# A change to a kernel

A Trainium2 kernel in Tile for eight cores. Each change is traced through the code before it is run; then its result is given, and at the end why.

## The inputs

From the reference program:

~~~python
kernel_name = 'mk_cond_resid_d1_seqx_r4_a0b8fd'
_drawn_inputs = setup_float32
def setup_float32(seed: int=0):
    np.random.seed(seed)
    _w = jnp.asarray
    def _rec_inputs():
        import jax
        import jax.numpy as jnp
        _rk = jax.random.key(0)
        x = -0.000125 + 0.9999 * jax.random.normal(jax.random.fold_in(_rk, 1), (32, 256, 256), jnp.float32)
        _lenS = 256 - jax.random.randint(jax.random.fold_in(_rk, 7), (32,), 0, max(1, 256 // 4) + 1, jnp.int32)
        _lenS2 = 256 - jax.random.randint(jax.random.fold_in(_rk, 8), (32,), 0, max(1, 256 // 4) + 1, jnp.int32)
        cond_1024 = -0.00493535 + 1.00056 * jax.random.normal(jax.random.fold_in(_rk, 11), (32, 256), jnp.float32)
        return (x, cond_1024)
    x, cond_1024 = _rec_inputs()
    def _L0_cond_setup():
        import jax, jax.numpy as jnp
        import numpy as np
        import math
        N, T, D, H = (64, 128, 256, 256)
        key = jax.random.key(0)
        k1, k2, k3, k4 = jax.random.split(key, 4)
        x = jax.random.normal(k1, (N, T, D), dtype=jnp.float32)
        h0 = jax.random.normal(k2, (N, H), dtype=jnp.float32)
        Wx = jax.random.normal(k3, (D, 4 * H), dtype=jnp.float32) / math.sqrt(D)
        Wh = jax.random.normal(k4, (H, 4 * H), dtype=jnp.float32) / math.sqrt(H)
        b = jnp.zeros((4 * H,), dtype=jnp.float32)
        return {'x': x, 'h0': h0, 'Wx': Wx, 'Wh': Wh, 'b': b}
    _L0_cond_all = _L0_cond_setup()
    _L0_cond_in = {k: v for k, v in _L0_cond_all.items() if k in ('Wx', 'Wh', 'b')}
    del _L0_cond_all
    return {'x': x, 'cond_1024': cond_1024, 'L0_cond_Wx': _L0_cond_in['Wx'], 'L0_cond_Wh': _L0_cond_in['Wh'], 'L0_cond_b': _L0_cond_in['b']}
def setup_float32(seed=0):
    import zlib
    import numpy as np
    out = dict(_drawn_inputs(seed))
    spreads = {'L0_cond_b': (0.0, 0.1)}
    factors = {'cond_1024': 4.679}
    for name, (base, spread) in spreads.items():
        noise = np.random.default_rng([zlib.crc32(name.encode()), seed]).standard_normal(out[name].shape)
        drawn = base * np.exp(spread * noise) if base else spread * noise
        out[name] = jnp.asarray(drawn.astype(out[name].dtype))
    for name, factor in factors.items():
        out[name] = (out[name] * factor).astype(out[name].dtype)
    return out
def setup_inputs():
    return {k: jnp.asarray(v).astype(jnp.bfloat16) for k, v in setup_float32(0).items()}
~~~

## The kernel

This version passes the check below.

~~~python
from concourse import mybir
import concourse.bass as bass
from concourse.masks import make_identity
from concourse.kernels.custom_comms.operand import get_peer_info
from concourse.libnrt import PhysicalAddress
from concourse.replica_groups import logical_to_physical_core_id
BF = mybir.dt.bfloat16
F32 = mybir.dt.float32
ACT = mybir.ActivationFunctionType
ALU = mybir.AluOpType
ENG = mybir.EngineType
AX = mybir.AxisListType
T = 256
S, L, W = 17, 14, 20
Q = T - S * L
K = W + L
R = 4
KA, KB = W - 1, K - 1
TOLC, TOLH = 2.0 ** -8, 2.0 ** -5
DIRECT = 2
ONE = 4
NBK = -(-W // L)
XP = (S + NBK) * R
XB = XP - R
HC = S * R
GC = HC // 2
def input_shard_spec():
    return {
        "x": (("core_a", "core_b", "hbm"), None, None),
        "cond_1024": (("core_a", "core_b", "hbm"), None),
    }
def jof(kk):
    return (kk - W) % L
def bof(kk):
    return (kk - W) // L + NBK
def sof(kk):
    return max(0, -((kk - W + Q) // L))
CH = {"i": 0, "f": 2, "o": 4, "g": 6}
def kernel(tc, ins, outs):
    nc = tc.nc
    x, cond = ins["x"], ins["cond_1024"]
    wx_d, wh_d, b_d = ins["L0_cond_Wx"], ins["L0_cond_Wh"], ins["L0_cond_b"]
    out = outs[0]
    mm = nc.tensor.matmul
    act = nc.scalar.activation
    tt = nc.vector.tensor_tensor
    with (
        tc.sbuf_pool(name="const", bufs=1) as const,
        tc.sbuf_pool(name="work", bufs=2) as work,
        tc.psum_pool(name="psum", bufs=1) as psum,
    ):
        xsb = const.tile([XP, L, 256], BF, name="xsb")
        wx = const.tile([128, 2, 1024], BF, name="wx")
        wh = const.tile([128, 2, 1024], BF, name="wh")
        bia = const.tile([128, 128], BF, name="bia")
        nc.vector.memset(bia[:], 0.0)
        h0 = const.tile([R, 256], BF, name="h0")
        xo2 = const.tile([4 * Q, 256], BF, name="xo2")
        jps = [jof(kk) for kk in range(L)]
        j0 = jps[0]
        jv = NBK * L - Q
        xblk = x[:, T - (S + NBK - 1) * L:T, :].rearrange("w (b j) d -> b w j d", j=L)
        nc.gpsimd.dma_start(out=xsb[XB:XP, jv:L], in_=x[:, 0:L - jv, :])
        def load_x(a, b):
            nc.sync.dma_start(out=xsb[0:XB, a:b], in_=xblk[:, :, a:b])
        load_x(j0, j0 + 2)
        wxv = wx_d[:, :].rearrange("(k p) g -> p k g", p=128)
        nc.sync.dma_start(out=wx[:, :, 0:512], in_=wxv[:, :, 0:512])
        nc.sync.dma_start(out=bia[0:8], in_=b_d[:].rearrange("(m p) -> m p", p=128))
        nc.sync.dma_start(out=wx[:, :, 512:1024], in_=wxv[:, :, 512:1024])
        load_x(j0 + 2, j0 + 3)
        nc.sync.dma_start(out=wh[:], in_=wh_d[:, :].rearrange("(k p) g -> p k g", p=128))
        nc.sync.dma_start(out=h0[:], in_=cond[:, :])
        load_x(j0 + 3, L)
        if j0 > 0:
            load_x(0, j0)
        nc.sync.dma_start(out=xo2[:], in_=x[:, 0:Q, :].rearrange("w t d -> t w d"))
        zz = const.tile([128, 384], BF, name="zz")
        nc.vector.memset(zz[:], 0.0)
        warm = const.tile([128, 1], F32, name="warm")
        act(warm[:], zz[:, 0:1], ACT.Sigmoid)
        idt = const.tile([128, 128], BF, name="idt")
        make_identity(nc, idt[:])
        sel = const.tile([128, 8, 64], BF, name="sel")
        nc.gpsimd.memset(sel[:], 0.0)
        nc.gpsimd.affine_select(
            out=sel[:], in_=sel[:], compare_op=ALU.not_equal, fill=1.0, base=0,
            pattern=[[-1, 8], [0, 64]], channel_multiplier=1,
        )
        hB = [const.tile([128, 2, HC], BF, name=f"hst{u}") for u in range(2)]
        cA = const.tile([128, 2, HC], F32, name="cA")
        hS = const.tile([128, 2, HC], BF, name="hS")
        cS = const.tile([128, 2, HC], F32, name="cS")
        hX = const.tile([128, 2, Q * R], BF, name="hX")
        one = const.tile([128, 1], BF, name="one")
        good = const.tile([128, 2], BF, name="good")
        goods = const.tile([128, 8, 2], BF, name="goods")
        thr = const.tile([128, 2], F32, name="thr")
        dev = const.tile([128, 2], F32, name="dev")
        flag = const.tile([1, 1], mybir.dt.int32, name="flag")
        xT = const.tile([128, L, 2, XP], BF, name="xT")
        xwA = const.tile([128, L, 8, XP], BF, name="xw")
        bT = const.tile([128, 8, 1], F32, name="bT")
        pieces = [(HC, j, 2) for j in range(0, L - ONE, 2)] + [(HC, j, 1) for j in range(L - ONE, L)] + [(Q * R, 0, 1)]
        NP = len(pieces) - 1
        osb = [const.tile([m, n, 256], BF, name=f"osb{u}") for u, (m, j, n) in enumerate(pieces)]
        every = [const.tile([m, 8, n, 256], BF, name=f"every{u}") for u, (m, j, n) in enumerate(pieces[:NP])]
        stage = [nc.dram_tensor(f"stage{u}", [8, R, m // R, n * 256], BF) if n == 1 else None for u, (m, j, n) in enumerate(pieces)]
        land = [every[u][:] if n == 2 else stage[u][:, :, :, :] for u, (m, j, n) in enumerate(pieces)]
        nc.vector.memset(cA[:], 0.0)
        nc.vector.memset(one[:], 1.0)
        bank = {n: psum.tile([128, 512], F32, name=f"b{n}") for n in ("f0", "f1", "i0", "i1", "g", "o")}
        pb = [psum.tile([128, 512], F32, name=f"bp{b}") for b in range(2)]
        tb = pb[1][:, 4 * XP:6 * XP]
        def gv(g, n):
            b, off = (bank[f"{n}{g}"], 0) if n in "fi" else (bank[n], 2 * GC * g)
            return b[:, off:off + 2 * GC].rearrange("p (m c) -> p m c", m=2)
        def first(g, kk):
            return R * sof(kk) if g == 0 else 0
        def cols(g, kk):
            return slice(g * GC + first(g, kk), (g + 1) * GC)
        def xcols(g, kk):
            c = cols(g, kk)
            return slice(c.start + R * bof(kk), c.stop + R * bof(kk))
        px = [b[:, 0:4 * XP].rearrange("p (m q) -> p m q", m=4) for b in pb]
        def c0of(j):
            return 0 if j >= jv else R
        def prep_mm(kk, b):
            a = c0of(jof(kk))
            for m in range(4 * b, 4 * b + 4):
                for k in range(2):
                    mm(px[b][:, m % 4, a:XP], wx[:, k, m * 128:(m + 1) * 128], xT[:, jof(kk), k, a:XP], start=(k == 0), stop=(k == 1))
        def prep_ev(kk, b):
            a = c0of(jof(kk))
            dst = xwA[:, jof(kk), 4 * b:4 * b + 4, a:XP]
            bb = bT[:, 4 * b:4 * b + 4].broadcast_to([128, 4, XP - a])
            if b == 0:
                t = work.tile([128, 4, XP], F32, name="pe0")
                nc.scalar.copy(t[:, :, a:XP], px[0][:, :, a:XP])
                nc.gpsimd.tensor_tensor(out=dst, in0=t[:, :, a:XP], in1=bb, op=ALU.add)
            else:
                tt(out=dst, in0=px[1][:, :, a:XP], in1=bb, op=ALU.add)
        def transp(j, pt):
            for k in range(2):
                xk = xsb[:, j, k * 128:(k + 1) * 128]
                if j >= jv:
                    mm(pt[:, k * XP:k * XP + R], xk, idt[0:XP, XB:XP], start=True, stop=True)
                mm(pt[:, k * XP + R:(k + 1) * XP], xk[0:XB], idt[0:XB, 0:XB], start=True, stop=True)
        def transp_ev(j, pt, eng):
            a = c0of(j)
            src, dst = pt.rearrange("p (k q) -> p k q", k=2)[:, :, a:XP], xT[:, j, :, a:XP]
            if eng == "v":
                nc.vector.tensor_copy(dst, src)
            else:
                nc.scalar.copy(dst, src)
        def dummy(n, dst):
            mm(dst[:, 0:n], zz[:, 0:128], zz[:, 0:n], start=True, stop=True)
        def inj(g, kk, names):
            a, xc, j = first(g, kk), xcols(g, kk), jof(kk)
            for n in names:
                c = CH[n]
                dst = gv(g, n)[:, :, a:GC]
                if kk < DIRECT:
                    mm(dst, bia[:], sel[:, c:c + 2, 0:GC - a], start=True, stop=False)
                    for m in range(2):
                        for k in range(2):
                            mm(dst[:, m], wx[:, k, (c + m) * 128:(c + m + 1) * 128], xT[:, j, k, xc], start=False, stop=(kk == 0 and m == 1 and k == 1))
                else:
                    mm(dst, idt[:], xwA[:, j, c:c + 2, xc], start=True, stop=False)
        def hb(kk):
            return hS if kk == KA else hB[kk % 2]
        def cb(kk):
            return cS if kk == KA else cA
        def hmm(g, kk, n):
            if kk == 0:
                return
            dst = gv(g, n)[:, :, first(g, kk):GC]
            for m in range(2):
                for k in range(2):
                    c0 = (CH[n] + m) * 128
                    mm(dst[:, m], wh[:, k, c0:c0 + 128], hb(kk - 1)[:, k, cols(g, kk)], start=False, stop=(k == 1 and m == 1))
        tmp = [dict(), dict()]
        def gate(g, kk, n):
            a = slice(first(g, kk), GC)
            t = tmp[g][n] = work.tile([128, 2, GC], BF if n == "o" else F32, name=f"s{n}{g}")
            act(t[:, :, a], gv(g, n)[:, :, a], ACT.Tanh if n == "g" else ACT.Sigmoid)
        def tanhc(g, kk):
            t = tmp[g]["t"] = work.tile([128, 2, GC], BF, name=f"th{g}")
            act(t[:, :, first(g, kk):GC], cb(kk)[:, :, cols(g, kk)], ACT.Tanh)
        def fc(g, kk):
            a = slice(first(g, kk), GC)
            t = tmp[g]["fc"] = work.tile([128, 2, GC], F32, name=f"fc{g}")
            tt(out=t[:, :, a], in0=tmp[g]["f"][:, :, a], in1=cb(kk - 1)[:, :, cols(g, kk)], op=ALU.mult)
        def ig(g, kk):
            a = slice(first(g, kk), GC)
            t = tmp[g]["ig"] = work.tile([128, 2, GC], F32, name=f"ig{g}")
            tt(out=t[:, :, a], in0=tmp[g]["i"][:, :, a], in1=tmp[g]["g"][:, :, a], op=ALU.mult)
        def cadd(g, kk):
            a = slice(first(g, kk), GC)
            tt(out=cb(kk)[:, :, cols(g, kk)], in0=tmp[g]["fc"][:, :, a], in1=tmp[g]["ig"][:, :, a], op=ALU.add)
        def hout(g, kk):
            a = slice(first(g, kk), GC)
            tt(out=hb(kk)[:, :, cols(g, kk)], in0=tmp[g]["o"][:, :, a], in1=tmp[g]["t"][:, :, a], op=ALU.mult)
        def out_x(kk):
            mm(pb[kk % 2][0:HC, 0:256], idt[0:XB, XB - HC:XB], xsb[0:XB, jof(kk)], start=True, stop=False)
        def out_mm(kk):
            for k in range(2):
                mm(pb[kk % 2][0:HC, k * 128:(k + 1) * 128], hB[kk % 2][:, k], idt[:], start=False, stop=(k == 1))
        def out_ev(kk):
            j = jof(kk)
            u = j // 2 if j < L - ONE else (L - ONE) // 2 + j - (L - ONE)
            dst, src = osb[u][:, j - pieces[u][1]], pb[kk % 2][0:HC]
            nc.scalar.copy(dst, src[:, 0:256])
            return u if j - pieces[u][1] == pieces[u][2] - 1 else None
        def out_first():
            mm(pb[1][0:Q * R, 0:256], idt[0:Q * R, 0:Q * R], xo2[:], start=True, stop=False)
            for k in range(2):
                mm(pb[1][0:Q * R, k * 128:(k + 1) * 128], hX[:, k], idt[:], start=False, stop=(k == 1))
        def scale():
            for n, (b, tol) in enumerate(((cS, TOLC), (hS, TOLH))):
                nc.vector.tensor_reduce(out=thr[:, n:n + 1], in_=b[:], op=ALU.max, axis=AX.XY, apply_absolute_value=True)
                nc.gpsimd.tensor_scalar(out=thr[:, n:n + 1], in0=thr[:, n:n + 1], scalar1=tol, scalar2=None, op0=ALU.mult)
        def check():
            ds = [const.tile([128, 2, HC - R], F32, name=f"d{n}") for n in range(2)]
            for d, a, b in zip(ds, (cA, hB[KB % 2]), (cS, hS)):
                tt(out=d[:], in0=a[:, :, 0:HC - R], in1=b[:, :, R:HC], op=ALU.subtract)
            for n in range(2):
                nc.vector.tensor_reduce(out=dev[:, n:n + 1], in_=ds[n][:], op=ALU.max, axis=AX.XY, apply_absolute_value=True)
            tt(out=good[:], in0=thr[:], in1=dev[:], op=ALU.is_ge)
        ov = out[:, Q:T, :].rearrange("(R w) (s j) d -> w s R j d", R=8, j=L)
        def store(u):
            m, j, n = pieces[u]
            ev = every[u][:].rearrange("(s w) R n d -> w s R (n d)", w=R)
            for w in range(R):
                nc.sync.dma_start(out=ov[w, :, :, j:j + n].rearrange("s R n d -> s R (n d)"), in_=ev[w])
        def send(col, u, rank, to):
            dst = every[u][:, rank].rearrange("p n d -> p (n d)") if pieces[u][2] == 2 else stage[u][rank].rearrange("w s e -> s w e")
            col.remote_dma(
                dst, osb[u][:].rearrange("p n d -> p (n d)"), remote_sem=col.sems[u],
                pid=to.peer_pid, routing_id=to.peer_routing_id, dma_engine_mask=to.peer_dma_mask)
        def store_stage(u):
            m, j, n = pieces[u]
            if n == 2:
                store(u)
                return
            src = stage[u][:, :, :, :].rearrange("R w s e -> (R w) s e")
            if u == NP:
                dst = out[:, 0:Q, :]
            else:
                dst = out[:, Q:T, :].rearrange("b (s j) d -> b s j d", j=L)[:, :, j:j + n].rearrange("b s j d -> b s (j d)")
            nc.sync.dma_start(out=dst, in_=src)
        with (
            tc.collective(replica_groups=[list(range(8))], shared_outs=land + [goods[:]], sems=NP + 2) as col,
            tc.manual_schedule(engines={ENG.PE, ENG.Activation, ENG.DVE, ENG.Pool}),
        ):
            for u in range(2):
                nc.vector.memset(hB[u][:], 0.0)
            for i in range(18):
                dummy(128, bank["f1"])
            for n, (b, e) in enumerate(zip(("i0", "o"), "va")):
                transp(jps[n], bank[b][:, 0:2 * XP])
                transp_ev(jps[n], bank[b][:, 0:2 * XP], e)
            for i in range(5):
                dummy(128, bank["f1"])
            def gates(g, kk):
                early = "fig" if kk < DIRECT or g == 0 else "fi"
                inj(g, kk, early)
                for n in "fig":
                    if n not in early:
                        inj(g, kk, n)
                    hmm(g, kk, n)
                    gate(g, kk, n)
                inj(g, kk, "o")
                hmm(g, kk, "o")
            for kk in range(K):
                pk = kk + 2 if DIRECT <= kk + 2 < L + DIRECT else None
                ek = kk + 1 if DIRECT <= kk + 1 < L + DIRECT else None
                ok = kk - 1 if kk - 1 >= W else None
                gates(0, kk)
                if kk > 0:
                    if ek is not None and ek > DIRECT:
                        prep_ev(ek, 1)
                    hout(1, kk - 1)
                fc(0, kk)
                ig(0, kk)
                cadd(0, kk)
                gate(0, kk, "o")
                if kk < 2:
                    transp(jps[kk + 2], tb)
                if kk == W - Q - 1:
                    hp = pb[1][:, 6 * XP:6 * XP + 2 * R].rearrange("p (k r) -> p k r", k=2)
                    for k in range(2):
                        mm(hp[:, k], h0[:, k * 128:(k + 1) * 128], idt[:R, :R], start=True, stop=True)
                if kk == 0:
                    mm(pb[1][:, 0:8], bia[:], idt[:, 0:8], start=True, stop=True)
                if kk + 2 < L:
                    transp_ev(jps[kk + 2], tb, "a")
                if kk == W - Q - 1:
                    nc.scalar.copy(hB[kk % 2][:, :, 0:R], hp)
                if kk == 0:
                    nc.scalar.copy(bT[:, :, 0], pb[1][:, 0:8])
                gates(1, kk)
                if ok is not None:
                    out_x(ok)
                    out_mm(ok)
                elif kk == W:
                    out_first()
                elif pk is None:
                    dummy(384, pb[0])
                fc(1, kk)
                ig(1, kk)
                tanhc(0, kk)
                hout(0, kk)
                gate(1, kk, "o")
                if W - Q <= kk < W:
                    nc.gpsimd.tensor_copy(hX[:, :, R * (kk - W + Q):R * (kk - W + Q + 1)], hb(kk)[:, :, 0:R])
                if pk is not None:
                    prep_mm(pk, 0)
                    prep_ev(pk, 0)
                    prep_mm(pk, 1)
                if 0 < kk < L - 3:
                    transp(jps[kk + 3], tb)
                cadd(1, kk)
                if kk == 0:
                    prep_ev(pk, 1)
                if ok is not None:
                    out_ev(ok)
                elif kk == W:
                    nc.scalar.copy(osb[NP][:, 0], pb[1][0:Q * R, 0:256])
                tanhc(1, kk)
                if kk == KA + 2:
                    scale()
            hout(1, K - 1)
            out_x(K - 1)
            out_mm(K - 1)
            out_ev(K - 1)
            check()
            order = [NP, *range(NP)]
            for arm in tc.SwitchCoreId([ENG.Pool, ENG.SP]):
                node, rank = arm.node_id_4, arm.logical % 8
                phys = [logical_to_physical_core_id(arm.logical - rank + r, node) for r in range(8)]
                chip = [PhysicalAddress.from_phys(p, node_id=node) for p in phys]
                to = [get_peer_info(pa, chip[0]) for pa in chip]
                for u in order:
                    send(col, u, rank, to[rank])
                if rank == 0:
                    for u in order:
                        col.wait_inc(col.sems[u], sum(bin(t.peer_dma_mask).count("1") for t in to), acquire=[land[u]])
                        store_stage(u)
            n = col.remote_dma_broadcast_einops(goods[:], good[:], remote_sem=col.sems[-1], repeat="R p f -> S p R f")
            col.wait_inc(col.sems[-1], n, acquire=[goods[:]])
            mm(pb[K % 2][0:1, 0:16], one[:], goods[:].rearrange("p R f -> p (R f)"), start=True, stop=True)
            with nc.allow_low_precision("a count up to 2048"):
                nc.vector.tensor_reduce(out=flag[:], in_=pb[K % 2][0:1, 0:16], op=ALU.add, axis=AX.X)
        ngood = nc.values_load(flag[0:1, 0:1], min_val=0, max_val=2048, skip_runtime_bounds_check_because="sum of 2048 zeros and ones")
        with tc.If(ngood < 2048):
            hE = hB[(K - 1) % 2]
            xj = const.tile([128, 2, 8, XP], BF, name="xj")
            xoj = const.tile([XB, 2, 256], BF, name="xoj")
            osF = const.tile([HC, L, 256], BF, name="osF")
            with tc.For_i(0, S):
                hN = work.tile([128, 2, HC], BF, name="hN")
                cN = work.tile([128, 2, HC], F32, name="cN")
                nc.vector.tensor_copy(hN[:], hE[:])
                nc.vector.tensor_copy(cN[:], cA[:])
                nc.vector.tensor_copy(hE[:, :, 0:R], hS[:, :, 0:R])
                nc.vector.tensor_copy(cA[:, :, 0:R], cS[:, :, 0:R])
                nc.vector.tensor_copy(hE[:, :, R:HC], hN[:, :, 0:HC - R])
                nc.vector.tensor_copy(cA[:, :, R:HC], cN[:, :, 0:HC - R])
                with tc.For_i(0, L // 2) as p:
                    nc.vector.tensor_copy(xj[:, :, :, R:XP], xwA[:, bass.ds(p * 2, 2), :, R:XP])
                    nc.vector.tensor_copy(xoj[:], xsb[0:XB, bass.ds(p * 2, 2)])
                    for u in range(2):
                        kk = W + u
                        po = pb[u][0:HC]
                        mm(po[:, 0:256], idt[0:XB, XB - HC:XB], xoj[:, u], start=True, stop=False)
                        fF = work.tile([128, 2, HC], F32, name="fF")
                        iF = work.tile([128, 2, HC], F32, name="iF")
                        gF = work.tile([128, 2, HC], F32, name="gF")
                        oF = work.tile([128, 2, HC], BF, name="oF")
                        tF = work.tile([128, 2, HC], BF, name="tF")
                        for n, dst in (("f", fF), ("i", iF), ("g", gF), ("o", oF)):
                            b = bank[n + "0" if n in "fi" else n][:, 0:2 * HC].rearrange("p (m c) -> p m c", m=2)
                            c = CH[n]
                            mm(b, idt[:], xj[:, u, c:c + 2, XP - HC:XP], start=True, stop=False)
                            for m in range(2):
                                for k in range(2):
                                    mm(b[:, m], wh[:, k, (c + m) * 128:(c + m + 1) * 128], hB[(kk - 1) % 2][:, k], start=False, stop=(k == 1 and m == 1))
                            act(dst[:], b, ACT.Tanh if n == "g" else ACT.Sigmoid)
                        tt(out=fF[:], in0=fF[:], in1=cA[:], op=ALU.mult)
                        tt(out=iF[:], in0=iF[:], in1=gF[:], op=ALU.mult)
                        tt(out=cA[:], in0=fF[:], in1=iF[:], op=ALU.add)
                        act(tF[:], cA[:], ACT.Tanh)
                        tt(out=hB[kk % 2][:], in0=oF[:], in1=tF[:], op=ALU.mult)
                        for k in range(2):
                            mm(po[:, k * 128:(k + 1) * 128], hB[kk % 2][:, k], idt[:], start=False, stop=(k == 1))
                        nc.scalar.copy(osF[:, bass.ds(p * 2 + u, 1)].rearrange("p o d -> p (o d)"), po[:, 0:256])
            with tc.collective(replica_groups=[list(range(8))], shared_outs=[e[:] for e in every[:NP]], sems=1) as col:
                n = sum(
                    col.remote_dma_broadcast_einops(
                        every[u][:].rearrange("p R n d -> p R (n d)"), osF[:, j:j + n].rearrange("p n d -> p (n d)"),
                        remote_sem=col.sems[0], repeat="R p f -> S p R f")
                    for u, (m, j, n) in enumerate(pieces[:NP])
                )
                col.wait_inc(col.sems[0], n, acquire=[e[:] for e in every[:NP]])
            for u in range(NP):
                store(u)
~~~

## The check

Each version is built for the chip and then run in the instruction-level simulator with its race detector on. The run must end, and the outputs must be finite and agree with the reference within bounds. A version can fail by a data race, a semaphore race, a deadlock, NaN or inf, wrong values, a read of memory that it has not written, or a refusal by the build. The simulator fills memory that was never written with NaN and refuses most reads of bytes that still belong to an earlier tile. Tile gives a tile its slot at its first write; tiles of one tag take their slots in the order in which the code first writes them, while other ready work may be reordered; a deadlock over slots is found when the kernel is built.

## Change 1, to the kernel above

~~~diff
--- before.py
+++ after.py
@@ -18,12 +18,13 @@
 KA, KB = W - 1, K - 1
 TOLC, TOLH = 2.0 ** -8, 2.0 ** -5
 DIRECT = 2
-ONE = 4
+ONE = 2
 NBK = -(-W // L)
-XP = (S + NBK) * R
+B = S + NBK
+XP = R * B
 XB = XP - R
-HC = S * R
-GC = HC // 2
+HC = R * S
+GC = 2 * S
 def input_shard_spec():
     return {
         "x": (("core_a", "core_b", "hbm"), None, None),
@@ -59,7 +60,7 @@
         jps = [jof(kk) for kk in range(L)]
         j0 = jps[0]
         jv = NBK * L - Q
-        xblk = x[:, T - (S + NBK - 1) * L:T, :].rearrange("w (b j) d -> b w j d", j=L)
+        xblk = x[:, T - (S + NBK - 1) * L:T, :].rearrange("w (b j) d -> w b j d", j=L)
         nc.gpsimd.dma_start(out=xsb[XB:XP, jv:L], in_=x[:, 0:L - jv, :])
         def load_x(a, b):
             nc.sync.dma_start(out=xsb[0:XB, a:b], in_=xblk[:, :, a:b])
@@ -74,7 +75,7 @@
         load_x(j0 + 3, L)
         if j0 > 0:
             load_x(0, j0)
-        nc.sync.dma_start(out=xo2[:], in_=x[:, 0:Q, :].rearrange("w t d -> t w d"))
+        nc.sync.dma_start(out=xo2[:], in_=x[:, 0:Q, :])
         zz = const.tile([128, 384], BF, name="zz")
         nc.vector.memset(zz[:], 0.0)
         warm = const.tile([128, 1], F32, name="warm")
@@ -87,26 +88,32 @@
             out=sel[:], in_=sel[:], compare_op=ALU.not_equal, fill=1.0, base=0,
             pattern=[[-1, 8], [0, 64]], channel_multiplier=1,
         )
-        hB = [const.tile([128, 2, HC], BF, name=f"hst{u}") for u in range(2)]
-        cA = const.tile([128, 2, HC], F32, name="cA")
-        hS = const.tile([128, 2, HC], BF, name="hS")
-        cS = const.tile([128, 2, HC], F32, name="cS")
-        hX = const.tile([128, 2, Q * R], BF, name="hX")
+        hB = [const.tile([128, 2, R, S], BF, name=f"hst{u}") for u in range(2)]
+        cA = const.tile([128, 2, R, S], F32, name="cA")
+        hS = const.tile([128, 2, R, S], BF, name="hS")
+        cS = const.tile([128, 2, R, S], F32, name="cS")
+        hX = const.tile([128, 2, R, Q], BF, name="hX")
+        selx = const.tile([XB, R, S], BF, name="selx")
         one = const.tile([128, 1], BF, name="one")
         good = const.tile([128, 2], BF, name="good")
         goods = const.tile([128, 8, 2], BF, name="goods")
         thr = const.tile([128, 2], F32, name="thr")
         dev = const.tile([128, 2], F32, name="dev")
         flag = const.tile([1, 1], mybir.dt.int32, name="flag")
-        xT = const.tile([128, L, 2, XP], BF, name="xT")
-        xwA = const.tile([128, L, 8, XP], BF, name="xw")
+        xT = const.tile([128, L, 2, R, B], BF, name="xT")
+        xwA = const.tile([128, L, 8, R, B], BF, name="xw")
         bT = const.tile([128, 8, 1], F32, name="bT")
         pieces = [(HC, j, 2) for j in range(0, L - ONE, 2)] + [(HC, j, 1) for j in range(L - ONE, L)] + [(Q * R, 0, 1)]
         NP = len(pieces) - 1
         osb = [const.tile([m, n, 256], BF, name=f"osb{u}") for u, (m, j, n) in enumerate(pieces)]
         every = [const.tile([m, 8, n, 256], BF, name=f"every{u}") for u, (m, j, n) in enumerate(pieces[:NP])]
-        stage = [nc.dram_tensor(f"stage{u}", [8, R, m // R, n * 256], BF) if n == 1 else None for u, (m, j, n) in enumerate(pieces)]
-        land = [every[u][:] if n == 2 else stage[u][:, :, :, :] for u, (m, j, n) in enumerate(pieces)]
+        land = [const.tile([128, 8, R, n * 256], BF, name=f"land{n}") for n in (1, 2)]
+        used = [0, 0]
+        stage = []
+        for m, j, n in pieces:
+            stage.append(land[n - 1][used[n - 1]:used[n - 1] + m // R])
+            used[n - 1] += m // R
+        nc.gpsimd.memset(xT[:, 0:jv, :, :, 0], 0.0)
         nc.vector.memset(cA[:], 0.0)
         nc.vector.memset(one[:], 1.0)
         bank = {n: psum.tile([128, 512], F32, name=f"b{n}") for n in ("f0", "f1", "i0", "i1", "g", "o")}
@@ -114,41 +121,35 @@
         tb = pb[1][:, 4 * XP:6 * XP]
         def gv(g, n):
             b, off = (bank[f"{n}{g}"], 0) if n in "fi" else (bank[n], 2 * GC * g)
-            return b[:, off:off + 2 * GC].rearrange("p (m c) -> p m c", m=2)
-        def first(g, kk):
-            return R * sof(kk) if g == 0 else 0
-        def cols(g, kk):
-            return slice(g * GC + first(g, kk), (g + 1) * GC)
-        def xcols(g, kk):
-            c = cols(g, kk)
-            return slice(c.start + R * bof(kk), c.stop + R * bof(kk))
+            return b[:, off:off + 2 * GC].rearrange("p (m r s) -> p m r s", m=2, r=2)
+        def sg(kk):
+            return slice(sof(kk), S)
+        def xs(kk):
+            return slice(sof(kk) + bof(kk), S + bof(kk))
         px = [b[:, 0:4 * XP].rearrange("p (m q) -> p m q", m=4) for b in pb]
-        def c0of(j):
-            return 0 if j >= jv else R
         def prep_mm(kk, b):
-            a = c0of(jof(kk))
             for m in range(4 * b, 4 * b + 4):
                 for k in range(2):
-                    mm(px[b][:, m % 4, a:XP], wx[:, k, m * 128:(m + 1) * 128], xT[:, jof(kk), k, a:XP], start=(k == 0), stop=(k == 1))
+                    mm(px[b][:, m % 4], wx[:, k, m * 128:(m + 1) * 128], xT[:, jof(kk), k].rearrange("p r b -> p (r b)"), start=(k == 0), stop=(k == 1))
         def prep_ev(kk, b):
-            a = c0of(jof(kk))
-            dst = xwA[:, jof(kk), 4 * b:4 * b + 4, a:XP]
-            bb = bT[:, 4 * b:4 * b + 4].broadcast_to([128, 4, XP - a])
+            dst = xwA[:, jof(kk), 4 * b:4 * b + 4].rearrange("p m r b -> p m (r b)")
+            bb = bT[:, 4 * b:4 * b + 4].broadcast_to([128, 4, XP])
             if b == 0:
                 t = work.tile([128, 4, XP], F32, name="pe0")
-                nc.scalar.copy(t[:, :, a:XP], px[0][:, :, a:XP])
-                nc.gpsimd.tensor_tensor(out=dst, in0=t[:, :, a:XP], in1=bb, op=ALU.add)
+                nc.scalar.copy(t[:], px[0])
+                nc.gpsimd.tensor_tensor(out=dst, in0=t[:], in1=bb, op=ALU.add)
             else:
-                tt(out=dst, in0=px[1][:, :, a:XP], in1=bb, op=ALU.add)
+                tt(out=dst, in0=px[1], in1=bb, op=ALU.add)
         def transp(j, pt):
+            pv = pt.rearrange("p (k r b) -> p k r b", k=2, r=R)
             for k in range(2):
                 xk = xsb[:, j, k * 128:(k + 1) * 128]
                 if j >= jv:
-                    mm(pt[:, k * XP:k * XP + R], xk, idt[0:XP, XB:XP], start=True, stop=True)
-                mm(pt[:, k * XP + R:(k + 1) * XP], xk[0:XB], idt[0:XB, 0:XB], start=True, stop=True)
+                    mm(pv[:, k, :, 0], xk, idt[0:XP, XB:XP], start=True, stop=True)
+                mm(pv[:, k, :, 1:B], xk[0:XB], idt[0:XB, 0:XB].rearrange("p (r b) -> p r b", r=R), start=True, stop=True)
         def transp_ev(j, pt, eng):
-            a = c0of(j)
-            src, dst = pt.rearrange("p (k q) -> p k q", k=2)[:, :, a:XP], xT[:, j, :, a:XP]
+            a = slice(0 if j >= jv else 1, B)
+            src, dst = pt.rearrange("p (q b) -> p q b", b=B)[:, :, a], xT[:, j].rearrange("p k r b -> p (k r) b")[:, :, a]
             if eng == "v":
                 nc.vector.tensor_copy(dst, src)
             else:
@@ -156,17 +157,17 @@
         def dummy(n, dst):
             mm(dst[:, 0:n], zz[:, 0:128], zz[:, 0:n], start=True, stop=True)
         def inj(g, kk, names):
-            a, xc, j = first(g, kk), xcols(g, kk), jof(kk)
+            j, rows = jof(kk), slice(2 * g, 2 * g + 2)
             for n in names:
                 c = CH[n]
-                dst = gv(g, n)[:, :, a:GC]
+                dst = gv(g, n)[:, :, :, sg(kk)]
                 if kk < DIRECT:
-                    mm(dst, bia[:], sel[:, c:c + 2, 0:GC - a], start=True, stop=False)
+                    mm(dst, bia[:], sel[:, c:c + 2, 0:2 * (S - sof(kk))], start=True, stop=False)
                     for m in range(2):
                         for k in range(2):
-                            mm(dst[:, m], wx[:, k, (c + m) * 128:(c + m + 1) * 128], xT[:, j, k, xc], start=False, stop=(kk == 0 and m == 1 and k == 1))
+                            mm(dst[:, m], wx[:, k, (c + m) * 128:(c + m + 1) * 128], xT[:, j, k, rows, xs(kk)], start=False, stop=(kk == 0 and m == 1 and k == 1))
                 else:
-                    mm(dst, idt[:], xwA[:, j, c:c + 2, xc], start=True, stop=False)
+                    mm(dst, idt[:], xwA[:, j, c:c + 2, rows, xs(kk)], start=True, stop=False)
         def hb(kk):
             return hS if kk == KA else hB[kk % 2]
         def cb(kk):
@@ -174,38 +175,35 @@
         def hmm(g, kk, n):
             if kk == 0:
                 return
-            dst = gv(g, n)[:, :, first(g, kk):GC]
+            dst = gv(g, n)[:, :, :, sg(kk)]
             for m in range(2):
                 for k in range(2):
                     c0 = (CH[n] + m) * 128
-                    mm(dst[:, m], wh[:, k, c0:c0 + 128], hb(kk - 1)[:, k, cols(g, kk)], start=False, stop=(k == 1 and m == 1))
+                    mm(dst[:, m], wh[:, k, c0:c0 + 128], hb(kk - 1)[:, k, 2 * g:2 * g + 2, sg(kk)], start=False, stop=(k == 1 and m == 1))
         tmp = [dict(), dict()]
         def gate(g, kk, n):
-            a = slice(first(g, kk), GC)
-            t = tmp[g][n] = work.tile([128, 2, GC], BF if n == "o" else F32, name=f"s{n}{g}")
-            act(t[:, :, a], gv(g, n)[:, :, a], ACT.Tanh if n == "g" else ACT.Sigmoid)
+            t = tmp[g][n] = work.tile([128, 2, 2, S], BF if n == "o" else F32, name=f"s{n}{g}")
+            act(t[:, :, :, sg(kk)], gv(g, n)[:, :, :, sg(kk)], ACT.Tanh if n == "g" else ACT.Sigmoid)
         def tanhc(g, kk):
-            t = tmp[g]["t"] = work.tile([128, 2, GC], BF, name=f"th{g}")
-            act(t[:, :, first(g, kk):GC], cb(kk)[:, :, cols(g, kk)], ACT.Tanh)
+            t = tmp[g]["t"] = work.tile([128, 2, 2, S], BF, name=f"th{g}")
+            act(t[:, :, :, sg(kk)], cb(kk)[:, :, 2 * g:2 * g + 2, sg(kk)], ACT.Tanh)
         def fc(g, kk):
-            a = slice(first(g, kk), GC)
-            t = tmp[g]["fc"] = work.tile([128, 2, GC], F32, name=f"fc{g}")
-            tt(out=t[:, :, a], in0=tmp[g]["f"][:, :, a], in1=cb(kk - 1)[:, :, cols(g, kk)], op=ALU.mult)
+            t = tmp[g]["fc"] = work.tile([128, 2, 2, S], F32, name=f"fc{g}")
+            tt(out=t[:, :, :, sg(kk)], in0=tmp[g]["f"][:, :, :, sg(kk)], in1=cb(kk - 1)[:, :, 2 * g:2 * g + 2, sg(kk)], op=ALU.mult)
         def ig(g, kk):
-            a = slice(first(g, kk), GC)
-            t = tmp[g]["ig"] = work.tile([128, 2, GC], F32, name=f"ig{g}")
-            tt(out=t[:, :, a], in0=tmp[g]["i"][:, :, a], in1=tmp[g]["g"][:, :, a], op=ALU.mult)
+            t = tmp[g]["ig"] = work.tile([128, 2, 2, S], F32, name=f"ig{g}")
+            tt(out=t[:, :, :, sg(kk)], in0=tmp[g]["i"][:, :, :, sg(kk)], in1=tmp[g]["g"][:, :, :, sg(kk)], op=ALU.mult)
         def cadd(g, kk):
-            a = slice(first(g, kk), GC)
-            tt(out=cb(kk)[:, :, cols(g, kk)], in0=tmp[g]["fc"][:, :, a], in1=tmp[g]["ig"][:, :, a], op=ALU.add)
+            tt(out=cb(kk)[:, :, 2 * g:2 * g + 2, sg(kk)], in0=tmp[g]["fc"][:, :, :, sg(kk)], in1=tmp[g]["ig"][:, :, :, sg(kk)], op=ALU.add)
         def hout(g, kk):
-            a = slice(first(g, kk), GC)
-            tt(out=hb(kk)[:, :, cols(g, kk)], in0=tmp[g]["o"][:, :, a], in1=tmp[g]["t"][:, :, a], op=ALU.mult)
+            tt(out=hb(kk)[:, :, 2 * g:2 * g + 2, sg(kk)], in0=tmp[g]["o"][:, :, :, sg(kk)], in1=tmp[g]["t"][:, :, :, sg(kk)], op=ALU.mult)
+        def flat(a):
+            return a.rearrange("p r s -> p (r s)")
         def out_x(kk):
-            mm(pb[kk % 2][0:HC, 0:256], idt[0:XB, XB - HC:XB], xsb[0:XB, jof(kk)], start=True, stop=False)
+            mm(pb[kk % 2][0:HC, 0:256], flat(selx[:]), xsb[0:XB, jof(kk)], start=True, stop=False)
         def out_mm(kk):
             for k in range(2):
-                mm(pb[kk % 2][0:HC, k * 128:(k + 1) * 128], hB[kk % 2][:, k], idt[:], start=False, stop=(k == 1))
+                mm(pb[kk % 2][0:HC, k * 128:(k + 1) * 128], flat(hB[kk % 2][:, k]), idt[:], start=False, stop=(k == 1))
         def out_ev(kk):
             j = jof(kk)
             u = j // 2 if j < L - ONE else (L - ONE) // 2 + j - (L - ONE)
@@ -215,42 +213,43 @@
         def out_first():
             mm(pb[1][0:Q * R, 0:256], idt[0:Q * R, 0:Q * R], xo2[:], start=True, stop=False)
             for k in range(2):
-                mm(pb[1][0:Q * R, k * 128:(k + 1) * 128], hX[:, k], idt[:], start=False, stop=(k == 1))
+                mm(pb[1][0:Q * R, k * 128:(k + 1) * 128], flat(hX[:, k]), idt[:], start=False, stop=(k == 1))
         def scale():
             for n, (b, tol) in enumerate(((cS, TOLC), (hS, TOLH))):
-                nc.vector.tensor_reduce(out=thr[:, n:n + 1], in_=b[:], op=ALU.max, axis=AX.XY, apply_absolute_value=True)
+                nc.vector.tensor_reduce(out=thr[:, n:n + 1], in_=b[:].rearrange("p a r s -> p (a r) s"), op=ALU.max, axis=AX.XY, apply_absolute_value=True)
                 nc.gpsimd.tensor_scalar(out=thr[:, n:n + 1], in0=thr[:, n:n + 1], scalar1=tol, scalar2=None, op0=ALU.mult)
         def check():
-            ds = [const.tile([128, 2, HC - R], F32, name=f"d{n}") for n in range(2)]
+            ds = [const.tile([128, 2 * R, S - 1], F32, name=f"d{n}") for n in range(2)]
             for d, a, b in zip(ds, (cA, hB[KB % 2]), (cS, hS)):
-                tt(out=d[:], in0=a[:, :, 0:HC - R], in1=b[:, :, R:HC], op=ALU.subtract)
+                a, b = (t[:].rearrange("p a r s -> p (a r) s") for t in (a, b))
+                tt(out=d[:], in0=a[:, :, 0:S - 1], in1=b[:, :, 1:S], op=ALU.subtract)
             for n in range(2):
                 nc.vector.tensor_reduce(out=dev[:, n:n + 1], in_=ds[n][:], op=ALU.max, axis=AX.XY, apply_absolute_value=True)
             tt(out=good[:], in0=thr[:], in1=dev[:], op=ALU.is_ge)
         ov = out[:, Q:T, :].rearrange("(R w) (s j) d -> w s R j d", R=8, j=L)
         def store(u):
             m, j, n = pieces[u]
-            ev = every[u][:].rearrange("(s w) R n d -> w s R (n d)", w=R)
+            ev = every[u][:].rearrange("(w s) R n d -> w s R (n d)", w=R)
             for w in range(R):
                 nc.sync.dma_start(out=ov[w, :, :, j:j + n].rearrange("s R n d -> s R (n d)"), in_=ev[w])
         def send(col, u, rank, to):
-            dst = every[u][:, rank].rearrange("p n d -> p (n d)") if pieces[u][2] == 2 else stage[u][rank].rearrange("w s e -> s w e")
-            col.remote_dma(
-                dst, osb[u][:].rearrange("p n d -> p (n d)"), remote_sem=col.sems[u],
-                pid=to.peer_pid, routing_id=to.peer_routing_id, dma_engine_mask=to.peer_dma_mask)
+            m, o = pieces[u][0] // R, osb[u][:].rearrange("p n d -> p (n d)")
+            bits = [1 << b for b in range(16) if to.peer_dma_mask >> b & 1]
+            col.remote_dma_fused([
+                bass.RemoteDMATransfer(
+                    dma_engine_mask=sum(bits[w::R]), srcs=[bass.Src(o[w * m:(w + 1) * m])],
+                    dsts=[bass.Dst(stage[u][:, rank, w], rid=to.peer_routing_id, pnc=to.peer_pid, write_sem=col.sems[u].sem)])
+                for w in range(R)
+            ])
         def store_stage(u):
             m, j, n = pieces[u]
-            if n == 2:
-                store(u)
-                return
-            src = stage[u][:, :, :, :].rearrange("R w s e -> (R w) s e")
             if u == NP:
-                dst = out[:, 0:Q, :]
+                dst = out[:, 0:Q, :].rearrange("b t d -> t b d")
             else:
-                dst = out[:, Q:T, :].rearrange("b (s j) d -> b s j d", j=L)[:, :, j:j + n].rearrange("b s j d -> b s (j d)")
-            nc.sync.dma_start(out=dst, in_=src)
+                dst = out[:, Q:T, :].rearrange("b (s j) d -> b s j d", j=L)[:, :, j:j + n].rearrange("b s j d -> s b (j d)")
+            nc.sync.dma_start(out=dst, in_=stage[u][:].rearrange("s R w e -> s (R w) e"))
         with (
-            tc.collective(replica_groups=[list(range(8))], shared_outs=land + [goods[:]], sems=NP + 2) as col,
+            tc.collective(replica_groups=[list(range(8))], shared_outs=[t[:] for t in land] + [goods[:]], sems=NP + 2) as col,
             tc.manual_schedule(engines={ENG.PE, ENG.Activation, ENG.DVE, ENG.Pool}),
         ):
             for u in range(2):
@@ -281,6 +280,8 @@
                     if ek is not None and ek > DIRECT:
                         prep_ev(ek, 1)
                     hout(1, kk - 1)
+                    if W - Q < kk <= W:
+                        nc.gpsimd.tensor_copy(hX[:, :, :, kk - 1 - W + Q], hb(kk - 1)[:, :, :, 0])
                 fc(0, kk)
                 ig(0, kk)
                 cadd(0, kk)
@@ -296,7 +297,7 @@
                 if kk + 2 < L:
                     transp_ev(jps[kk + 2], tb, "a")
                 if kk == W - Q - 1:
-                    nc.scalar.copy(hB[kk % 2][:, :, 0:R], hp)
+                    nc.scalar.copy(hB[kk % 2][:, :, :, 0], hp)
                 if kk == 0:
                     nc.scalar.copy(bT[:, :, 0], pb[1][:, 0:8])
                 gates(1, kk)
@@ -312,8 +313,6 @@
                 tanhc(0, kk)
                 hout(0, kk)
                 gate(1, kk, "o")
-                if W - Q <= kk < W:
-                    nc.gpsimd.tensor_copy(hX[:, :, R * (kk - W + Q):R * (kk - W + Q + 1)], hb(kk)[:, :, 0:R])
                 if pk is not None:
                     prep_mm(pk, 0)
                     prep_ev(pk, 0)
@@ -323,6 +322,8 @@
                 cadd(1, kk)
                 if kk == 0:
                     prep_ev(pk, 1)
+                elif kk == L:
+                    nc.gpsimd.tensor_copy(selx[:], idt[0:XB, 0:XB].rearrange("p (r b) -> p r b", r=R)[:, :, NBK - 1:B - 1])
                 if ok is not None:
                     out_ev(ok)
                 elif kk == W:
@@ -345,7 +346,7 @@
                     send(col, u, rank, to[rank])
                 if rank == 0:
                     for u in order:
-                        col.wait_inc(col.sems[u], sum(bin(t.peer_dma_mask).count("1") for t in to), acquire=[land[u]])
+                        col.wait_inc(col.sems[u], sum(bin(t.peer_dma_mask).count("1") for t in to), acquire=[stage[u]])
                         store_stage(u)
             n = col.remote_dma_broadcast_einops(goods[:], good[:], remote_sem=col.sems[-1], repeat="R p f -> S p R f")
             col.wait_inc(col.sems[-1], n, acquire=[goods[:]])
@@ -355,34 +356,36 @@
         ngood = nc.values_load(flag[0:1, 0:1], min_val=0, max_val=2048, skip_runtime_bounds_check_because="sum of 2048 zeros and ones")
         with tc.If(ngood < 2048):
             hE = hB[(K - 1) % 2]
-            xj = const.tile([128, 2, 8, XP], BF, name="xj")
+            xj = const.tile([128, 2, 8, R, S], BF, name="xj")
             xoj = const.tile([XB, 2, 256], BF, name="xoj")
             osF = const.tile([HC, L, 256], BF, name="osF")
             with tc.For_i(0, S):
-                hN = work.tile([128, 2, HC], BF, name="hN")
-                cN = work.tile([128, 2, HC], F32, name="cN")
+                hN = work.tile([128, 2, R, S], BF, name="hN")
+                cN = work.tile([128, 2, R, S], F32, name="cN")
                 nc.vector.tensor_copy(hN[:], hE[:])
                 nc.vector.tensor_copy(cN[:], cA[:])
-                nc.vector.tensor_copy(hE[:, :, 0:R], hS[:, :, 0:R])
-                nc.vector.tensor_copy(cA[:, :, 0:R], cS[:, :, 0:R])
-                nc.vector.tensor_copy(hE[:, :, R:HC], hN[:, :, 0:HC - R])
-                nc.vector.tensor_copy(cA[:, :, R:HC], cN[:, :, 0:HC - R])
+                nc.vector.tensor_copy(hE[:, :, :, 0], hS[:, :, :, 0])
+                nc.vector.tensor_copy(cA[:, :, :, 0], cS[:, :, :, 0])
+                for a in range(2):
+                    nc.vector.tensor_copy(hE[:, a, :, 1:S], hN[:, a, :, 0:S - 1])
+                    nc.vector.tensor_copy(cA[:, a, :, 1:S], cN[:, a, :, 0:S - 1])
                 with tc.For_i(0, L // 2) as p:
-                    nc.vector.tensor_copy(xj[:, :, :, R:XP], xwA[:, bass.ds(p * 2, 2), :, R:XP])
+                    for u in range(2):
+                        nc.vector.tensor_copy(xj[:, u], xwA[:, bass.ds(p * 2 + u, 1), :, :, NBK:B].rearrange("p o m r s -> p (o m) r s"))
                     nc.vector.tensor_copy(xoj[:], xsb[0:XB, bass.ds(p * 2, 2)])
                     for u in range(2):
                         kk = W + u
                         po = pb[u][0:HC]
-                        mm(po[:, 0:256], idt[0:XB, XB - HC:XB], xoj[:, u], start=True, stop=False)
-                        fF = work.tile([128, 2, HC], F32, name="fF")
-                        iF = work.tile([128, 2, HC], F32, name="iF")
-                        gF = work.tile([128, 2, HC], F32, name="gF")
-                        oF = work.tile([128, 2, HC], BF, name="oF")
-                        tF = work.tile([128, 2, HC], BF, name="tF")
+                        mm(po[:, 0:256], flat(selx[:]), xoj[:, u], start=True, stop=False)
+                        fF = work.tile([128, 2, R, S], F32, name="fF")
+                        iF = work.tile([128, 2, R, S], F32, name="iF")
+                        gF = work.tile([128, 2, R, S], F32, name="gF")
+                        oF = work.tile([128, 2, R, S], BF, name="oF")
+                        tF = work.tile([128, 2, R, S], BF, name="tF")
                         for n, dst in (("f", fF), ("i", iF), ("g", gF), ("o", oF)):
-                            b = bank[n + "0" if n in "fi" else n][:, 0:2 * HC].rearrange("p (m c) -> p m c", m=2)
+                            b = bank[n + "0" if n in "fi" else n][:, 0:2 * HC].rearrange("p (m r s) -> p m r s", m=2, r=R)
                             c = CH[n]
-                            mm(b, idt[:], xj[:, u, c:c + 2, XP - HC:XP], start=True, stop=False)
+                            mm(b, idt[:], xj[:, u, c:c + 2], start=True, stop=False)
                             for m in range(2):
                                 for k in range(2):
                                     mm(b[:, m], wh[:, k, (c + m) * 128:(c + m + 1) * 128], hB[(kk - 1) % 2][:, k], start=False, stop=(k == 1 and m == 1))
@@ -393,7 +396,7 @@
                         act(tF[:], cA[:], ACT.Tanh)
                         tt(out=hB[kk % 2][:], in0=oF[:], in1=tF[:], op=ALU.mult)
                         for k in range(2):
-                            mm(po[:, k * 128:(k + 1) * 128], hB[kk % 2][:, k], idt[:], start=False, stop=(k == 1))
+                            mm(po[:, k * 128:(k + 1) * 128], flat(hB[kk % 2][:, k]), idt[:], start=False, stop=(k == 1))
                         nc.scalar.copy(osF[:, bass.ds(p * 2 + u, 1)].rearrange("p o d -> p (o d)"), po[:, 0:256])
             with tc.collective(replica_groups=[list(range(8))], shared_outs=[e[:] for e in every[:NP]], sems=1) as col:
                 n = sum(
~~~

### Trace

1. Hunks in order.
- Constants: `ONE` 4→2; `B = 19` is new; `XP = 76`, `XB = 72`, `HC = 68`, `GC = 34` keep their values. NBK = 2, Q = 18, K = 34.
- Loads: `xblk` and `xo2` become row-major (w, then block or time).
- State tiles gain axes `[R, S]`; `selx` is new; `xT` and `xwA` gain `[R, B]`; two SBUF `land` tiles replace the DRAM stages; a memset is added on `xT`.
- `gv`, `sg`, `xs`: a group is now two rows × 17 chains.
- prep, transp, inj, hmm and the elementwise helpers are reindexed.
- out_x, out_mm, check and store are reindexed; `send` uses `remote_dma_fused`; `store_stage` is rewritten.
- The `hX` copy moves; the `selx` copy is added at kk = 14; `acquire` takes `stage[u]`; the fallback is reindexed.

2. Loads. `xblk` covers 18·14 = 252 steps from time 4, giving [4,18,n,256] into 72 partitions: partition w·18+b holds time 4+14b+j. `xo2` gives w·18+t. Partitions 72..75 hold the first four times for j ≥ jv = 10. Element counts agree.

3. Transposition: does each column reach (r, b)? `pv` splits 152 columns into k=2, r=4, b=19. `mm(pv[:, k, :, 1:B], ...)` writes 4×18 columns against identity columns w·18+b, so block b lands at (w, b+1). For j ≥ 10, `pv[:, k, :, 0]` receives row w from partitions 72..75. For j < 10, `xk[0:XB]` avoids the unwritten partitions. Both matmuls have start and stop set, so a cleared bit loses no sum. `transp_ev` copies blocks 1..18 or 0..18. Correct.

4. prep now reads all 76 columns, including b = 0 for j < 10. Is that NaN? `nc.gpsimd.memset(xT[:, 0:jv, :, :, 0], 0.0)` writes exactly j 0..9, both k and all four r; `transp_ev` writes the rest, and for j 10..13 all 19. Every byte has a writer. The memset has three free dimensions in SBUF, legal on Pool. `pe0` is now written and read in full.

5. First trips. sof(0) = sof(1) = 1 and sof(2) = 0; bof is 0 for kk 0..5, 1 for 6..19, 2 for 20..33. At kk = 0 `xs` is 1..16, and each row has 16 chains. The bias write puts `sel[:, c:c+2, 0:32]`, [2,32], into a PSUM view [2,2,16]. Counts match at 64, and all the values in one m are the same, so order cannot matter. Whether the builder demands equal ranks is not in the lines; element streams are what the instruction carries. At kk = 2 `xs` is 0..16, and at kk = 33 it is 2..18, within 19.

6. h0: at kk = 1 `hp` [128,2,4] goes to `hB[1][:, :, :, 0]`. `hout(·,1)` writes only s 1..16, so neither order destroys it. gates(0,2) reads s 0 of rows 0,1 after it. `cA` at s = 0 is still the memset zero. Chain 0 therefore starts properly at kk = 2.

7. PSUM placement: `gv` of f and i uses 68 columns; g and o use offsets 0 and 68. Group 1's start clears bits in the bank it shares with group 0. Does group 0 still accumulate? `gate(0, kk, "o")` precedes `gates(1, kk)`, and g is read within gates(0), so both of group 0's accumulations are complete. The PSUM skill page says a start clears bits, not data, so nothing is lost.

8. `hX`: chain 0 of all four rows now spans both groups, so the copy must follow `hout(1, ·)`. It stands right after `hout(1, kk - 1)` for kk 3..20, index kk−3 = 0..17; first source hb(2), last hb(19) = hS. `out_first` at kk = 20 comes later in the same trip. hB is overwritten by `hout(0, kk+1)` a trip later, a dependency Tile tracks. The 18 columns are complete.

9. `selx`: blocks 1..17 of 18 are selected, so column w·17+s picks partition w·18+s+1, time 4+14(s+1)+j = 18+14s+j, the wanted output time. It is written at kk = 14; out_x first runs at kk = 21. The Pool copy reads SBUF `idt`, legal. `flat(hB[..][:, k])` is 68 contiguous columns in the same row order.

10. Check: `p (a r) s` gives [128,8,17]; a 0..15 against b 1..16, tile [128,8,16]. Chain s at KB is compared with chain s+1 at KA. `scale` at kk = 21 follows hout(1,19), issued at kk = 20. Sound.

11. Pieces: j = 0,2,..,10 (six, n = 2), j = 12, 13, then the first piece; NP = 8. In `out_ev`, j = 12 → u = 6 and j = 13 → 7. sems = 10: u uses 0..8 and the last is 9. `land` for n = 2 uses 6·17 = 102 partitions; n = 1 uses 17+17+18 = 52. Both fit in 128, without overlap.

12. Space: every is 6·8192+2·4096 = 57344 bytes, as before; land adds 16384+32768 = 49152. The rest of const is about 61 KB and work about 15 KB, so about 183 KB against roughly 208 KiB. It fits.

13. Send: row w's 17 (or 18) partitions of osb go to `stage[u][:, rank, w]`, [17, n·256]; shapes match. Masks `bits[w::R]` partition the peer's bits, so the increments, if one per engine as the old wait counted, still add to the same sum. A mask with fewer than four bits would leave a transfer with none; mask width and the fused call's body are not printed. Eight ranks and four rows hit disjoint bytes.

14. Receive: the wait on `sems[u]` acquires `stage[u]`, a slice of a shared output, and only those bytes are read. The destination for NP is t, b, d = [18,32,256] against s (R w) e; the others are [17,32,n·256]. Batch = 4·rank + w. Correct. Each semaphore has one waiter and one set of senders.

15. Fallback: `xj[:, u]` takes blocks 2..18, 17 of them; banks hold 136 columns as m, r, s. The shift per `a` moves chains 0..15 to 1..16 from the copies hN and cN, so no overlap arises. `osF` rows w·17+s suit `(w s) R n d`. `every` is now first touched here, as a shared output, and read after its acquire.

16. Weighing: the layout conversion is consistent everywhere traced, and no race, unwritten read or illegal operand appears. The riskiest access is the fused remote write into `stage[u][:, rank, w]`; the wait on the sum of mask bits with `acquire=[stage[u]]` closes it, provided every row receives at least one engine. The next risk is the unequal rank of the `sel` matmul. The forecast is a pass, with the remaining doubt in a build refusal or a missed count at the send.

Verdict before the run: it passes the check (chance of passing: 70 in 100).

### Result

The version passed the check.

## Why change 1 passed

A near version read memory that it had not written, or went out of bounds:

~~~text
concourse.bass_interp.WorkerFailure: Worker process crashed during simulation: 1 (exit code 1), 2 (exit code 1), 3 (exit code 1), 4 (exit code 1), 5 (exit code 1), 6 (exit code 1), 7 (exit code 1), 8 (exit code 1)
Worker 1 raised RuntimeError: Attempt to read data for sbuf tensor hS_138 (id: 19) accessed memory that's partially uninitialized
(The other workers' errors are in this exception's `raised`, and on stderr.)
~~~

From that version to this one:

~~~diff
--- before.py
+++ after.py
@@ -281,4 +281,6 @@
                         prep_ev(ek, 1)
                     hout(1, kk - 1)
+                    if W - Q < kk <= W:
+                        nc.gpsimd.tensor_copy(hX[:, :, :, kk - 1 - W + Q], hb(kk - 1)[:, :, :, 0])
                 fc(0, kk)
                 ig(0, kk)
@@ -312,6 +314,4 @@
                 hout(0, kk)
                 gate(1, kk, "o")
-                if W - Q <= kk < W:
-                    nc.gpsimd.tensor_copy(hX[:, :, :, kk - W + Q], hb(kk)[:, :, :, 0])
                 if pk is not None:
                     prep_mm(pk, 0)
~~~

The dangerous place is the `hX` copy. With tiles laid out `[R, S]`, group `g` owns rows `2 * g:2 * g + 2`. Chain 0 of the four rows, `hb(kk)[:, :, :, 0]`, is therefore complete only after `hout(0, kk)` and `hout(1, kk)`. In the kernel before the change, columns `0:R` all lay in group 0's 34 columns, so a copy after `hout(0, kk)` was enough.

`hout(1, kk)` is issued in the next trip, as `hout(1, kk - 1)`. The version puts the copy directly behind that line, under `if W - Q < kk <= W`. It runs at kk 3 to 20, reads `hb(2)` to `hb(19)` and fills indices 0 to 17, before `out_first()` at kk = 20.

The near version kept the copy behind `hout(0, kk)`. At kk = 19, `hb(19)` is `hS`, which has no memset, and rows 2 and 3 had no writer yet. The message names `hS_138` as "partially uninitialized"; it does not name the reader, but the diff moves this copy and nothing else, and the fault goes with it, so the reader is this copy. At kk 2 to 18 the same copy would take rows 2 and 3 of an `hB` tile from its memset or an earlier trip: initialised, hence silent (not run separately). Dependencies follow the order in which the code writes its instructions, so a read placed before its writer gets older bytes.

On a chip. No chip run of this version is shown, and a pass in the simulator leaves that open.

The trace in hindsight. Step 8 decided it: "chain 0 of all four rows now spans both groups, so the copy must follow `hout(1, ·)`". It did not note that an early copy would meet unwritten bytes only in `hS`. Step 16 ranked the fused send as the riskiest access, while the near version broke at the copy of step 8. Step 5's doubt over unequal ranks in the `sel` matmul is settled for the build and simulator by the pass. Step 13 rested on the unprinted mask width and the body of `remote_dma_fused`; the pass shows that the counts were met in this run, not what the masks hold.

To carry over. When a layout change moves the split between two groups onto another axis, recheck each read that spans the split: it must be written after the last group's write, and a preset buffer can hide the fault that an unset one such as `hS` reveals.
